# A change to a kernel

A Trainium2 kernel in raw Bass. Each change is traced through the code before it is run; then its result is given, and at the end why.

## The inputs

From the reference program:

~~~python
kernel_name = 'mk_adaln_d1_jaxref_r2_1c199f'
~~~

The reference program's inputs, by name, type and shape:

~~~text
L0_attn_x: float32 [1, 8192, 512]
L0_attn_Wq: float32 [1024, 512]
L0_attn_Wk: float32 [1024, 512]
L0_attn_Wv: float32 [1024, 512]
L0_attn_Wo: float32 [512, 1024]
L0_attn_Wg: float32 [1024, 512]
L0_attn_Wog: float32 [1024, 512]
L0_attn_Wd: float32 [16, 512]
L0_attn_bd: float32 [16]
L0_attn_norm_w: float32 [1024]
L0_ffn_W_r: float32 [512, 512]
L0_ffn_W_k: float32 [512, 512]
L0_ffn_W_v: float32 [512, 512]
L0_ffn_mu_r: float32 [512]
L0_ffn_mu_k: float32 [512]
L0_c: float32 [1, 512]
L0_wmod: float32 [512, 3072]
~~~

## The kernel

This version passes the check below. Parts that the changes do not touch are left out, as marked.

~~~python
from contextlib import ExitStack
import concourse.bass as bass
from concourse import mybir
F32 = mybir.dt.float32
F32R = mybir.dt.float32r
ALU = mybir.AluOpType
ACT = mybir.ActivationFunctionType
P = 128
DM = 512
HID = 1024
H = 16
DH = HID // H
TOK = 8192
CH = 128
NC = 2
T = NC * CH
NT = TOK // T
KD = DM // P
NP = HID // P
# ... lines 20 to 22 left out
def hold(eng, sem, value):
    if isinstance(value, int) and value <= 0:
        return
    eng.wait_ge(sem, value)
# ... lines 27 to 38 left out
def prepare(nc, t, jobs, name, norm=None, x_first=None, first=None):
    NS, NB = 4, 4
    is_mod = [len(job) == 2 for job in jobs]
    before = lambda flags, n: sum(flags[:n])
    banks_before = lambda n: 4 * (n - before(is_mod, n))
    with ExitStack() as ctx:
        stage = [ctx.enter_context(nc.sbuf_tensor(f"{name}_stage{n}", [P, 4, 512], F32)) for n in range(NS)]
        sums = ctx.enter_context(nc.sbuf_tensor(f"{name}_sums", [P, 2, 512], F32))
        bank = [ctx.enter_context(nc.psum_tensor(f"{name}_ps{n}", [P, 512], F32)) for n in range(NB)]
# ... lines 48 to 112 left out
        def _(pool):
            if first:
                pool.wait_ge(s["filled"], 1)
                one = t["ones"][:, :]
                nc.gpsimd.affine_select(out=t["ident"][:, :], in_=one, compare_op=ALU.is_equal, fill=0.0, base=0,
                                        pattern=[[-1, P]], channel_multiplier=1)
                nc.gpsimd.affine_select(out=t["upto"][:, :], in_=one, compare_op=ALU.is_ge, fill=0.0, base=0,
                                        pattern=[[1, P]], channel_multiplier=-1)
                nc.gpsimd.affine_select(out=t["after"][:, :], in_=one, compare_op=ALU.is_gt, fill=0.0, base=0,
                                        pattern=[[-1, P]], channel_multiplier=1).then_inc(s["masks"], 1)
# ... lines 123 to 143 left out
        def _(dve):
# ... lines 145 to 150 left out
                nc.vector.tensor_scalar(silu[:, 1, :], silu[:, 0, :], 1.0, None, ALU.add).then_inc(s["one"], 1)
# ... lines 152 to 163 left out
            for n, job in enumerate(jobs):
# ... lines 165 to 182 left out
                if is_mod[n]:
                    m = before(is_mod, n)
                    dve.wait_ge(loaded[n % NS], 16 * (n // NS + 1))
                    for k in range(KD):
                        rows, weight = stage[n % NS][:, k, :], t["silu_c"][:, k:k + 1]
# ... lines 188 to 191 left out
                        else:
                            dve.wait_ge(s["sum"], KD * m + k)
                            nc.vector.scalar_tensor_tensor(out=sums[:, m % 2, :], in0=rows, scalar=weight, in1=sums[:, m % 2, :],
                                                           op0=ALU.mult, op1=ALU.add).then_inc(s["sum"], 1)
# ... lines 196 to 224 left out
def weight_steps(nc, t, jobs, s, loaded, stage, scaled, bank):
    NS, NB = len(stage), len(bank)
# ... lines 227 to 235 left out
        earlier = [m for m in range(n) if scales[m]]
# ... lines 237 to 255 left out
    def round_hi(act, n):
        for k, (hi, _, col_scale) in enumerate(jobs[n][2]):
# ... lines 258 to 262 left out
            if col_scale is None:
                nc.scalar.copy(hi, src[:, :]).then_inc(s["hi"], 1)
            else:
                nc.scalar.activation(hi, src[:, :], ACT.Copy, scale=col_scale).then_inc(s["hi"], 1)
    def rest_lo(dve, n):
        for k, (hi, lo, col_scale) in enumerate(jobs[n][2]):
# ... lines 269 to 272 left out
            else:
                nc.vector.scalar_tensor_tensor(out=lo, in0=src[:, :], scalar=col_scale, in1=hi.bitcast(F32),
                                               op0=ALU.mult, op1=ALU.subtract).then_inc(s["lo"], 1)
# ... lines 276 to 278 left out
USES = [(kind, b) for b in range(4) for kind in KINDS] + [("v", b) for b in range(4)]
# ... lines 280 to 284 left out
def attention_pass(nc, t, W, norm, h_parts, next_jobs, stage, h_next, h_loaded, wmod_v, x_v, o_v, h_v, cum_v, cum_b):
    with ExitStack() as ctx:
        def sb(name, shape, dt=F32):
            return ctx.enter_context(nc.sbuf_tensor(name, shape, dt))
# ... lines 289 to 291 left out
        hT, h_hi, h_lo = h_parts
        q = sb("q", [P, NP, T])
# ... lines 294 to 306 stand in the diff
        gate = sb("gate", [P, 2, T])
# ... lines 308 to 327 stand in the diff
        s.update(norm["s"])
        store = [ctx.enter_context(nc.semaphore(f"a_store{n}")) for n in range(2)]
        spread = [ctx.enter_context(nc.semaphore(f"a_spread{n}")) for n in range(4)]
        grow = [ctx.enter_context(nc.semaphore(f"a_grow{n}")) for n in range(2)]
        w_bank = [psJ[0], psJ[1], *(psT[:, n:n + 2, :].rearrange("p k t -> p (k t)") for n in (0, 2))]
# ... lines 333 to 337 left out
        def evacuated(eng, i, u):
# ... lines 339 to 342 left out
            kind, b = USES[u]
            if kind == "k":
                hold(eng, s["k"], NP * i + b + 1)
            else:
                hold(eng, s["by_act"], NA * i + BY_ACT.index(USES[u]) + 1)
        def proj_done(i, use):
# ... lines 349 to 359 stand in the diff
                         cum_b[i, 1, 2 * p:2 * p + 2, :].unsqueeze(1).to_broadcast([2, DH, T])
                         ).then_inc(grow[p % 2], 16)
        m_buffer = [m_rows, cum_rows[:, :, :, :].rearrange("p a b t -> p a (b t)")]
# ... lines 363 to 366 left out
        def store_o(sp, j, p):
            sp.wait_ge(s["o"], NP * j + p + 1)
            sp.dma_start(o_v[j, :, p, :, :], o[:, p % 2, :, :]).then_inc(store[p % 2], 16)
        def sp_tile(sp, i, gla, proj, prep, opens=False):
            j = i - 1
            for p in range(NP):
# ... lines 373 to 378 left out
                if gla and p + 4 < NP:
                    spread_rows(sp, j, p + 4)
                if gla and p + 2 < NP:
                    grow_rows(sp, j, p + 2)
# ... lines 383 to 389 stand in the diff
                        grow_rows(sp, i, pair)
                if gla and (p > 0 or not opens):
# ... lines 392 to 399 left out
                if not proj and p == 7:
                    for part, h in enumerate(h_next):
# ... lines 402 to 408 stand in the diff
                        sp.dma_start(h_v[i, :, part, :, :], h[:, :, :].bitcast(F32)).then_inc(s["h_kept"], 16)
        @block.sync
        def _(sp):
# ... lines 412 to 421 left out
            sp_tile(sp, NT, True, False, 0)
            store_o(sp, NT - 1, NP - 1)
# ... lines 424 to 436 stand in the diff
                    wh, wl = (a[:, k, at:at + n] for a in W["v0" if b < 4 else "v1"])
                    last = three_passes(nc, bank[:, 0:n], hh, hl, wh, wl, k == 0, k == KD - 1)
                else:
                    wh, wl = (a[:, k, b * P:(b + 1) * P] for a in W[kind])
                    last = three_passes(nc, bank[:, 0:T], wh, wl, h_hi[:, k, :], h_lo[:, k, :], k == 0, k == KD - 1)
                if k == 0 and turns_decay:
                    nc.tensor.transpose(psN, w_new[:, 0:2, :].rearrange("p a b -> p (a b)"),
                                        t["ident"][:, :]).then_inc(s["n_turned"], 1)
            last.then_inc(s["proj"], 1)
        def turn_x(pe, n):
            pe.wait_ge(s["xn"], NC * (n + 1))
            hold(pe, s["hT"], KD * n)
            hold(pe, s["w_new"], n - 1)
            for k in range(KD):
                for c in range(NC):
# ... lines 452 to 476 stand in the diff
            for b in range(KD):
                last = nc.tensor.matmul(psM[:, b:b + 1], m_sums[:, b * P:(b + 1) * P], t["ones"][:, 0:1],
                                        start=True, stop=True)
            last.then_inc(s["m_read"], 1)
        def pe_tile(pe, i, gla, proj, prep, opens=False):
            j = i - 1
            for p in range(NP):
# ... lines 484 to 488 left out
                if gla:
                    pe.wait_ge(s["k"], n + 1)
                    hold(pe, s["prob"], n)
                    for c in range(NC):
                        last = nc.tensor.transpose(psX[:, c, :], kg[:, p, c * CH:(c + 1) * CH], t["ident"][:, :])
                    last.then_inc(s["kT"], 1)
# ... lines 495 to 534 stand in the diff
                    turn_w(pe, p - 2)
                if p == 0 and gla:
                    project(j, "v", 5, pe)
                if p > 0 and proj:
                    project(i, "q", p - 1, pe)
                    if p == 6:
                        pe.wait_ge(s["w_new"], i + 1)
# ... lines 542 to 551 left out
        def _(pe):
# ... lines 553 to 555 left out
            with pe.Fori(2, NT - 2) as i:
                pe_tile(pe, i, True, True, 2)
            pe_tile(pe, NT - 2, True, True, 1)
# ... lines 559 to 566 stand in the diff
                act.wait_ge(s["xT"], KD * n + 2 * (k // 2) + 2)
                nc.scalar.activation(hT[:, k, :], psT[:, k, :], ACT.Identity, bias=t["mod"][:, SA, k:k + 1],
                                     scale=t["ca1"][:, k:k + 1]).then_inc(s["hT"], 1)
        def round_h(act, i):
# ... lines 571 to 573 left out
            for k in range(KD):
                nc.scalar.copy(h_hi[:, k, :], hT[:, k, :]).then_inc(s["h_hi"], 1)
        def copy_v(act, i, b):
# ... lines 577 to 586 left out
            last.then_inc(s["by_act"], 1)
        def copy_g(act, i, b):
            act.wait_ge(s["proj"], proj_done(i, ("g", b)))
            hold(act, s["k"], NP * i + b - 1)
            nc.scalar.activation(gate[:, b % 2, :], psJ[USES.index(("g", b)) % 2][:, 0:T], ACT.Tanh,
                                 scale=0.5).then_inc(s["by_act"], 1)
        def softplus(act, i):
            act.wait_ge(s["softin"], i + 1)
            nc.scalar.activation(zt[:, 0, :, :], zt[:, 2, :, :], ACT.Exp).then_inc(s["e1"], 1)
            act.wait_ge(s["e1"], i + 1)
            nc.scalar.activation(zt[:, 2, :, :], zt[:, 0, :, :], ACT.Ln, bias=1.0).then_inc(s["l"], 1)
        def copy_q(act, i, b):
            act.wait_ge(s["proj"], proj_done(i, ("q", b)))
            hold(act, s["score"], NP * (i - 1) + b + 1)
            hold(act, s["qg"], NP * (i - 1) + b + 1)
            nc.scalar.copy(q[:, b, :], psJ[USES.index(("q", b)) % 2][:, 0:T]).then_inc(s["by_act"], 1)
        def turn_decay(act, i):
# ... lines 604 to 610 stand in the diff
            hold(act, s["state"], n + 1 - NP)
            hold(act, s["gla"], n - 1)
            nc.scalar.copy(held[:, p % 2, :], state[:, p, :]).then_inc(s["held"], 1)
# ... lines 614 to 620 stand in the diff
                n = NP * j + p
                if gla:
                    act.wait_ge(s["mask"], n + 1)
                    hold(act, s["gla"], n - 1)
                    if p == 0:
# ... lines 626 to 632 stand in the diff
                    if p == 6 and proj:
                        turn_decay(act, i)
                    if p == 1:
# ... lines 636 to 663 left out
        def _(act):
            affine_h(act, 0)
            act.wait_ge(s["zero"], 1)
# ... lines 667 to 675 left out
        def norm_stats(dve, n):
# ... lines 677 to 686 left out
            nc.vector.tensor_scalar(var_eps[:, :], mv[:, :, 1], LN_EPS, None, ALU.add).then_inc(s["var_eps"], 1)
        def norm_x(dve, n):
            dve.wait_ge(s["rstd"], n + 1)
            for c in range(NC):
                nc.vector.tensor_scalar(x[:, c, :], x[:, c, :], mv[:, c, 0:1], rstd[:, c:c + 1], ALU.subtract,
                                        ALU.mult).then_inc(s["xn"], 1)
# ... lines 693 to 696 left out
        def gate_k(dve, i, b):
            dve.wait_ge(s["by_act"], act_done(i, ("g", b)))
            dve.wait_ge(s["proj"], proj_done(i, ("k", b)))
            hold(dve, s["score"], NP * (i - 1) + b + 1)
            nc.vector.scalar_tensor_tensor(out=kg[:, b, :], in0=gate[:, b % 2, :], scalar=1.0,
                                           in1=psJ[USES.index(("k", b)) % 2][:, 0:T], op0=ALU.add,
                                           op1=ALU.mult).then_inc(s["k"], 1)
        def grow_q(dve, j, p):
            n = NP * j + p
# ... lines 706 to 713 stand in the diff
            for k in range(KD):
                rows, weight = m_buffer[m % 2][:, k, :], t["silu_c"][:, k:k + 1]
                if k == 0:
                    nc.vector.tensor_scalar(m_sums[:, :], rows, weight, None, ALU.mult).then_inc(s["m_sum"], 1)
                else:
                    dve.wait_ge(s["m_sum"], KD * m + k)
                    nc.vector.scalar_tensor_tensor(out=m_sums[:, :], in0=rows, scalar=weight, in1=m_sums[:, :],
                                                   op0=ALU.mult, op1=ALU.add).then_inc(s["m_sum"], 1)
        def keep_mod(dve, m):
            v, g = MODS[m], t["mod"][:, MODS[m], :]
            dve.wait_ge(s["m_read"], m + 1)
            nc.vector.tensor_copy(g, psM).then_inc(s["m_out"], 1)
            dve.wait_ge(s["m_out"], m + 1)
            if v == CB:
                nc.vector.tensor_scalar(t["cb1"][:, :], g, 1.0, None, ALU.add)
            if v in (GA, GB):
                nc.vector.tensor_scalar(sign[:, 0, :], g, 0.0, 2.0, ALU.is_ge, ALU.mult)
                nc.vector.scalar_tensor_tensor(out=sign[:, 1, :], in0=g, scalar=-1.0, in1=g, op0=ALU.mult,
                                               op1=ALU.max).then_inc(s["gate"], 1)
                dve.wait_ge(s["gate"], 3 * m + 1)
                nc.vector.tensor_scalar(sign[:, 2, :], sign[:, 1, :], 0.25, None, ALU.max)
                nc.vector.tensor_scalar(sign[:, 3, :], sign[:, 0, :], -1.0, None, ALU.add).then_inc(s["gate"], 1)
                dve.wait_ge(s["gate"], 3 * m + 2)
                nc.vector.tensor_tensor(t["ga" if v == GA else "gb"][:, :], sign[:, 2, :], sign[:, 3, :],
                                        ALU.mult).then_inc(s["gate"], 1)
                dve.wait_ge(s["gate"], 3 * m + 3)
        def dve_tile(dve, i, gla, proj, prep, opens=False):
            j = i - 1
            for p in range(NP):
                n = NP * j + p
                if not gla and p - 1 in MOD_STEPS:
                    keep_mod(dve, MOD_STEPS.index(p - 1))
                if not gla and p in MOD_STEPS:
                    weigh_mod(dve, MOD_STEPS.index(p))
                if p == 5 and proj:
                    dve.wait_ge(s["by_act"], act_done(i, ("v", 3)))
                    nc.vector.tensor_tensor(zt[:, 1, :, :], zt[:, 0, :, :],
                                            t["bd"][:, :].unsqueeze(1).to_broadcast([P, NC, H]),
                                            ALU.add).then_inc(s["zb"], 1)
                    dve.wait_ge(s["zb"], i + 1)
                    nc.vector.scalar_tensor_tensor(out=zt[:, 2, :, :], in0=zt[:, 1, :, :], scalar=-1.0,
                                                   in1=zt[:, 1, :, :], op0=ALU.mult, op1=ALU.min).then_inc(s["softin"], 1)
                if gla:
                    if p == 0:
                        dve.wait_ge(s["cur"], i)
                    dve.wait_ge(s["kT"], n + 1)
                    hold(dve, s["inc"], n)
                    nc.vector.tensor_tensor(
                        kw[:, :, :].rearrange("p c (h d) -> p c h d", h=2),
                        psX.rearrange("p c (h d) -> p c h d", h=2),
                        w_cur[:, 2, :, 2 * p:2 * p + 2].unsqueeze(3).to_broadcast([P, NC, 2, DH]),
                        ALU.mult).then_inc(s["kw"], 1)
                    grow_q(dve, j, p)
                    if not proj and p >= 3:
# ... lines 768 to 781 stand in the diff
                if p == 5 and proj:
                    dve.wait_ge(s["l"], i + 1)
# ... lines 784 to 794 stand in the diff
                    norm_x(dve, i + 1)
                if p == 4 and prep > 1:
                    norm_stats(dve, i + 2)
                if p == 5 and prep > 1:
# ... lines 799 to 801 left out
            if proj:
                dve.wait_ge(s["w_new"], i + 1)
# ... lines 804 to 815 stand in the diff
            dve_tile(dve, 1, True, True, 2, True)
            with dve.Fori(2, NT - 2) as i:
                dve_tile(dve, i, True, True, 2)
            dve_tile(dve, NT - 2, True, True, 1)
            dve_tile(dve, NT - 1, True, True, 0)
            dve_tile(dve, NT, True, False, 0)
            for n in (NW - 2, NW - 1):
                rest_w(dve, n)
# ... lines 824 to 841 stand in the diff
                    rsqrt(pool, i + 1)
                if p == 4 and prep > 1:
# ... lines 844 to 857 stand in the diff
            return ctx.enter_context(nc.sbuf_tensor(name, shape, dt))
        def ps(name, shape):
# ... lines 860 to 886 left out
        psT = ps("psT2", [P, KD, T])
# ... lines 888 to 890 left out
        psK = psW + psG
        s = signals(nc, ctx, "b", "xb ol og sg sq sum4 sum2 sum1 ss ve3 rstd3 z zh zl wo x1 "
                 "st2 mv2 ve2 rstd2 xn2 xT2 h2 prev mixr xr_hi xr prevk mixk xk_hi xk last rr rs kt relu k2 ka_hi ka "
                 "kv fin1 fin keep store zero")
        s["hl"] = h_loaded
        block = ctx.enter_context(nc.Block())
        def load_h(sp, i):
            for part, h in enumerate((h_hi, h_lo)):
# ... lines 899 to 908 stand in the diff
                hold(sp, s["keep"], i)
                sp.dma_start(x1[:, :, :], x_v[i]).then_inc(s["xb"], 16)
            if prep:
# ... lines 912 to 936 left out
        def rows_product(bank, a_hi, a_lo, w, c, half, blocks, ready=()):
            for k in range(blocks):
                for at, eng, sem, value in ready:
# ... lines 940 to 949 left out
        def pe_tile(pe, i, att, ffn, prep, behind=False):
# ... lines 951 to 968 left out
            if att:
# ... lines 970 to 972 left out
                    last = nc.tensor.matmul(psR[0][:, c:c + 1], sq[:, 0, c * CH:(c + 1) * CH], t["ones"][:, 0:1],
                                            start=True, stop=True)
                last.then_inc(s["ss"], 1)
                hold(pe, s["relu"], KD * j)
                for c in range(NC):
                    ready = [(2 * n, pe, s["zl"], 4 * i + n + 1) for n in range(4)]
                    rows_product(psW[c], z_hi, z_lo, W["o"], c, 0, NP, ready if c == 0 else ()).then_inc(s["wo"], 1)
# ... lines 980 to 986 left out
            if ffn:
# ... lines 988 to 997 left out
                for c in range(NC):
                    ready = [(k, pe, s["ka"], KD * j + k + 1) for k in range(KD)]
                    rows_product(psR[c], ra_hi, ra_lo, W["v2"], c, 0, KD, ready if c == 0 else ()).then_inc(s["kv"], 1)
# ... lines 1001 to 1092 left out
        def dve_tile(dve, i, att, ffn, prep):
            j = i - 1
            if att:
                dve.wait_ge(s["sq"], 2 * (i + 1))
                for n in range(4):
                    cols = o[:, 2 * n:2 * n + 2, :]
                    dve.wait_ge(s["sg"], 4 * i + n + 1)
                    nc.vector.tensor_tensor(cols, cols, og[:, n % 2, :, :], ALU.mult).then_inc(s["z"], 1)
# ... lines 1101 to 1104 left out
                nc.vector.tensor_scalar(var_eps[:, 1, :], psR[0][:, 0:NC], 1.0 / HID, RMS_EPS, ALU.mult,
                                        ALU.add).then_inc(s["ve3"], 1)
            if ffn:
# ... lines 1108 to 1114 left out
                nc.vector.tensor_copy(h2[:, :, 0:1], h2[:, :, T:T + 1]).then_inc(s["last"], 1)
            if att:
                dve.wait_ge(s["rstd3"], i + 1)
                dve.wait_ge(s["xb"], 16 * (i + 1))
                for c in range(NC):
                    dve.wait_ge(s["wo"], NC * i + c + 1)
                    nc.vector.scalar_tensor_tensor(out=x1[:, c, :], in0=psW[c][:, :], scalar=rstd[:, 1, c:c + 1],
                                                   in1=x1[:, c, :], op0=ALU.mult, op1=ALU.add).then_inc(s["x1"], 1)
# ... lines 1123 to 1134 left out
            if ffn:
                for c in range(NC):
                    dve.wait_ge(s["kv"], NC * j + c + 1)
                    nc.vector.tensor_tensor(r[:, c, :], psR[c][:, :], r[:, c, :], ALU.mult).then_inc(s["fin1"], 1)
                    dve.wait_ge(s["fin1"], NC * j + c + 1)
                    nc.vector.tensor_tensor(r[:, c, :], x1_old[:, c, :], r[:, c, :], ALU.add).then_inc(s["fin"], 1)
# ... lines 1141 to 1144 left out
        def _(dve):
            nc.vector.memset(h2[:, :, 0:1], 0.0).then_inc(s["zero"], 1)
            dve.wait_ge(s["zero"], 1)
# ... lines 1148 to 1154 left out
        def rsqrt(pool, which, n, ready, done):
            pool.wait_ge(ready, n + 1)
            nc.gpsimd.tensor_tensor(rstd[:, which, :], var_eps[:, which, :], t["minus_half"][:, 0:NC],
                                    ALU.pow).then_inc(done, 1)
        def pool_tile(pool, i, att, ffn, prep):
            if att:
                pool.wait_ge(s["sq"], 2 * (i + 1))
                nc.gpsimd.tensor_tensor(sq[:, 0:4, :], sq[:, 0:4, :], sq[:, 4:8, :], ALU.add).then_inc(s["sum4"], 1)
                pool.wait_ge(s["sum4"], i + 1)
                nc.gpsimd.tensor_tensor(sq[:, 0:2, :], sq[:, 0:2, :], sq[:, 2:4, :], ALU.add).then_inc(s["sum2"], 1)
                pool.wait_ge(s["sum2"], i + 1)
                nc.gpsimd.tensor_tensor(sq[:, 0, :], sq[:, 0, :], sq[:, 1, :], ALU.add).then_inc(s["sum1"], 1)
                rsqrt(pool, 1, i, s["ve3"], s["rstd3"])
                rsqrt(pool, 0, i, s["ve2"], s["rstd2"])
        @block.gpsimd
        def _(pool):
            pool_tile(pool, 0, True, False, True)
            pool_tile(pool, 1, True, True, True)
            with pool.Fori(2, NT - 1) as i:
                pool_tile(pool, i, True, True, True)
            pool_tile(pool, NT - 1, True, True, False)
def adaln_gla_block(nc, x, wq, wk, wv, wo, wg, wog, wd, bd, norm_w, w_r, w_k, w_v, mu_r, mu_k, c, wmod, out):
# ... lines 1177 to 1185 stand in the diff
    with ExitStack() as ctx:
        t = {}
        for name, shape, dt in (
            ("ones", [P, P], F32), ("ident", [P, P], F32), ("upto", [P, P], F32), ("after", [P, P], F32),
# ... lines 1190 to 1201 left out
        def rows(w, n):
            return w.rearrange("(n r p) d -> n p r d", r=4, p=P)[n]
        with ExitStack() as first:
            W = {name: pair(first, name, KD, HID) for name in "qgk"}
# ... lines 1206 to 1213 left out
            for name, w in (("q", wq), ("g", wg), ("k", wk), ("v", wv)):
                for n in range(2):
                    half = t["half"][:, 0:1] if name == "k" else None
                    into, at = (W[f"v{n}"], 0) if name == "v" else (W[name], n * 512)
# ... lines 1218 to 1222 left out
        with ExitStack() as second:
# ... lines 1224 to 1239 left out
            with ExitStack() as between:
                stage = [between.enter_context(nc.sbuf_tensor(f"w_stage{n}", [P, 4, 512], F32)) for n in range(3)]
# ... lines 1242 to 1262 left out
~~~

## The check

Each version is built for the chip and then run in the instruction-level simulator with its race detector on. The run must end, and the outputs must be finite and agree with the reference within bounds. A version can fail by a data race, a semaphore race, a deadlock, NaN or inf, wrong values, a read of memory that it has not written, or a refusal by the build. The simulator fills memory that was never written with NaN and refuses most reads of bytes that still belong to an earlier tile.

## Change 1, to the kernel above

~~~diff
--- before.py
+++ after.py
@@ -294,13 +294,13 @@
         kg = sb("kg", [P, NP, T])
         v = sb("v", [P, NC, HID])
         o = sb("o", [P, 2, NC, CH])
-        prob = sb("prob", [P, 2, 4, CH])
+        prob = sb("prob", [P, 2, 4, DH])
         g_raw = sb("g_raw", [P, NC * H])
         sb("q_filler", [P, 16])
         cum_rows = sb("cum_rows", [P, 4, 4, CH])
         state = sb("state", [P, NP, DH])
         held = sb("held", [P, 2, DH])
-        mid = sb("mid", [P, 2, DH])
+        mid = sb("mid", [P, 2, 3, DH])
         kw = sb("kw", [P, NC, P])
         qg = sb("qg", [P, 2, T])
         grown = sb("grown", [P, 2, T])
@@ -308,20 +308,23 @@
         stats, mv, var_eps, rstd = (norm[part][:, 0] for part in ("stats", "mv", "var_eps", "rstd"))
         zt = sb("zt", [P, 3, NC, H])
         cum_out = sb("cum_out", [2 * NC * H, CH])
-        w_new = sb("w_new", [P, 4, NC * H])
+        w_new = sb("w_new", [P, 5, NC * H])
         w_cur = sb("w_cur", [P, 3, NC, H])
-        w_all = sb("w_all", [P, NC, NP])
+        w_all = sb("w_all", [P, NC, 2, NP])
+        g_half = sb("g_half", [P, 2, NC * H])
+        later = sb("later", [P, DH])
         tick = sb("tick", [P, 2])
         m_rows = sb("m_rows", [P, KD, 512])
         m_sums = sb("m_sums", [P, 512])
         sign = sb("sign", [P, 4, KD])
         psB = ps("psB", [P, 2, 4, CH])
-        psS, psX, psK = psB[:, :, 0:2, :], psB[:, 0, 2:4, :], psB[:, 1, 2:4, 0:DH]
+        psS, psX = psB[:, :, 0, :], psB[:, 0, 2:4, :]
+        psK = psB[:, :, 1, :].rearrange("p b (c d) -> p b c d", c=NC)
         psP = ps("psP", [P, 2, 4, CH])
         psO, psN = psP[:, :, 0, :], psP[0:2 * NC * H, 0, 1, :]
         psJ = [ps(f"psJ{n}", [P, 512]) for n in range(2)]
         psT = ps("psT", [P, KD, T])
-        psC = psT[:, 1, NC * H:4 * NC * H]
+        psC = psT[:, 1, NC * H:5 * NC * H]
         psM = psP[:, 1, 2, 0:KD]
         s = signals(nc, ctx, "a", "xT hT h_hi h_lo h_kept zb softin e1 l soft g_raw cum w_new n_turned n_out n_rows "
                  "m_sum m_read m_out gate cur proj by_act k e mask score prob kT kw inc mid state held qg gla o zero")
@@ -349,11 +352,14 @@
             return NU * i + USES.index(use) + 1
         def act_done(i, use):
             return NA * i + BY_ACT.index(use) + 1
+        def rows_of(p):
+            return cum_rows[:, p % 4, 0:2, :]
         def spread_rows(sp, i, p):
             hold(sp, s["e"], NP * i + p - 3)
-            sp.dma_start(cum_rows[:, p % 4, :, :].rearrange("p (h c) t -> p h (c t)", h=2),
-                         cum_b[i, 0, 2 * p:2 * p + 2, :].unsqueeze(0).to_broadcast([P, 2, T])
-                         ).then_inc(spread[p % 4], 16)
+            for b in range(2):
+                sp.dma_start(rows_of(p)[b * DH:(b + 1) * DH, :, :],
+                             cum_b[i, 0, 2 * p:2 * p + 2, b * CH:(b + 1) * CH].unsqueeze(0).to_broadcast([DH, 2, CH])
+                             ).then_inc(spread[p % 4], 16)
         def grow_rows(sp, i, p):
             hold(sp, s["qg"], NP * i + p - 1)
             sp.dma_start(grown[:, p % 2, :],
@@ -383,7 +389,7 @@
                 if p == 7 and not gla:
                     sp.wait_ge(s["m_sum"], KD * len(MODS))
                 if p == 7 and proj:
-                    sp.wait_ge(s["n_rows"], 16 * (i + 1))
+                    sp.wait_ge(s["n_rows"], 32 * (i + 1))
                     for pair in range(4):
                         spread_rows(sp, i, pair)
                     for pair in range(2):
@@ -402,7 +408,8 @@
                         sp.dma_start(h[:, :, :].bitcast(F32), h_v[0, :, part, :, :]).then_inc(h_loaded, 16)
                 if p == 6 and proj:
                     sp.wait_ge(s["n_out"], i + 1)
-                    sp.dma_start(cum_v[i], cum_out[:, :]).then_inc(s["n_rows"], 16)
+                    for b in range(2):
+                        sp.dma_start(cum_v[i, :, b, :, :], cum_out[:, b * DH:(b + 1) * DH]).then_inc(s["n_rows"], 16)
                 if p == 0 and proj:
                     sp.wait_ge(s["h_lo"], KD * (i + 1))
                     for part, h in enumerate((h_hi, h_lo)):
@@ -424,13 +431,15 @@
             for n in range(2):
                 sp.wait_ge(store[n], 16 * NP // 2 * NT)
             sp.wait_ge(s["h_kept"], 32 * NT)
-        def project(i, kind, b, pe, turns_decay=False):
+        def project(i, kind, b, pe, turns_decay=False, ready=None):
             u = USES.index((kind, b))
             bank = psJ[u % 2]
             evacuated(pe, i, u - 2)
             for k in range(KD):
                 if u == 0:
                     pe.wait_ge(s["h_lo"], KD * i + k + 1)
+                if ready and k == KD - 1:
+                    ready()
                 if kind == "v":
                     c, at, n = (b // 2, b % 2 * VZ, VZ) if b < 4 else (b - 4, 0, 512)
                     hh, hl = (a[:, k, c * CH:(c + 1) * CH] for a in (h_hi, h_lo))
@@ -452,25 +461,35 @@
                     last = nc.tensor.transpose(psT[:, k, c * CH:(c + 1) * CH], x[:, c, k * P:(k + 1) * P],
                                                t["ident"][:, :])
                 last.then_inc(s["xT"], 1)
-        def weigh_v(pe, n, p):
+        def o_ready(pe, n):
             pe.wait_ge(s["prob"], n + 1)
-            pe.wait_ge(s["mid"], n + 1)
+            pe.wait_ge(s["mid"], 3 * (n + 1))
             pe.wait_ge(s["held"], n + 1)
             pe.wait_ge(s["qg"], n + 1)
             hold(pe, s["o"], n)
-            for c in range(NC):
-                for h in range(2):
-                    side = (h + c) % 2
-                    nc.tensor.matmul(psO[side * DH:(side + 1) * DH, h, :], v[:, c, p * P + h * DH:p * P + (h + 1) * DH],
-                                     prob[:, p % 2, 2 * h + c, :], start=True, stop=False, tile_position=(0, side * DH))
-        def add_held(pe, p):
-            for c, s_in in enumerate((held, mid)):
-                for h in range(2):
-                    r, side = slice(h * DH, (h + 1) * DH), (h + c) % 2
-                    last = nc.tensor.matmul(psO[side * DH:(side + 1) * DH, h, :], s_in[r, p % 2, :],
-                                            qg[r, p % 2, c * CH:(c + 1) * CH], start=False, stop=True,
-                                            tile_position=(h * DH, side * DH))
-            last.then_inc(s["gla"], 1)
+        def kv_ready(pe, j, p):
+            n = NP * j + p
+            pe.wait_ge(s["kw"], n + 1)
+            hold(pe, s["state"], n)
+            pe.wait_ge(s["by_act"], act_done(j, ("q", p)))
+            pe.wait_ge(s["by_act"], act_done(j, ("v", 5 if p > 3 else 3)))
+        def weigh_v(pe, p):
+            for h in range(2):
+                for b in range(2):
+                    for c in range(NC):
+                        nc.tensor.matmul(psO[c * DH:(c + 1) * DH, b, h * DH:(h + 1) * DH],
+                                         v[b * DH:(b + 1) * DH, c, p * P + h * DH:p * P + (h + 1) * DH],
+                                         prob[b * DH:(b + 1) * DH, p % 2, 2 * h + c, :], start=h == 0, stop=False,
+                                         tile_position=(b * DH, c * DH))
+        def add_held(pe, p, cross):
+            for h in range(2):
+                b, r = (h + cross) % 2, slice(h * DH, (h + 1) * DH)
+                for c in range(NC):
+                    s_in = mid[r, p % 2, 2 * c + b - 1, :] if c or b else held[r, p % 2, :]
+                    last = nc.tensor.matmul(psO[c * DH:(c + 1) * DH, b, r], s_in,
+                                            qg[r, p % 2, c * CH + b * DH:c * CH + (b + 1) * DH], start=False, stop=cross == 1,
+                                            tile_position=(h * DH, c * DH))
+            return last
         def finish_mod(pe, m):
             pe.wait_ge(s["m_sum"], KD * (m + 1))
             hold(pe, s["m_out"], m)
@@ -495,40 +514,47 @@
                 if p == 6 and proj:
                     pe.wait_ge(s["g_raw"], i + 1)
                     pe.wait_ge(s["hT"], KD * (i + 2 if prep else i + 1))
-                    for n3, m in enumerate(("upto", "after", "ones")):
-                        last = nc.tensor.matmul(psC[:, n3 * NC * H:(n3 + 1) * NC * H], t[m][:, :], g_raw[:, :],
-                                                start=True, stop=True)
+                    for n3, m in enumerate(("upto", "after")):
+                        nc.tensor.matmul(psC[:, n3 * NC * H:(n3 + 1) * NC * H], t[m][:, :], g_raw[:, :],
+                                         start=True, stop=True)
+                    last = nc.tensor.matmul(psC[:, 2 * NC * H:4 * NC * H], t["ones"][:, :],
+                                            g_half[:, :, :].rearrange("p b n -> p (b n)"), start=True, stop=True)
                     last.then_inc(s["cum"], 1)
-                if p == 0 and gla:
-                    project(j, "v", 4, pe)
-                if p > 0 and proj:
-                    project(i, "g", p - 1, pe)
-                if gla:
-                    if p > 0 or not opens:
+                follows = p > 0 or not opens
+                def ready():
+                    if follows:
                         if p == 7 and proj:
                             pe.wait_ge(s["n_out"], i + 1)
-                        weigh_v(pe, n - 1, (p - 1) % NP)
-                    pe.wait_ge(s["kw"], n + 1)
-                    hold(pe, s["state"], n)
-                    pe.wait_ge(s["by_act"], act_done(j, ("q", p)))
-                    pe.wait_ge(s["by_act"], act_done(j, ("v", 5 if p > 3 else 3)))
+                        o_ready(pe, n - 1)
+                    kv_ready(pe, j, p)
+                if p == 0 and gla:
+                    project(j, "v", 4, pe, ready=ready)
+                elif proj and p > 0:
+                    project(i, "g", p - 1, pe, ready=ready if gla else None)
+                elif gla:
+                    ready()
+                if gla:
+                    if follows:
+                        weigh_v(pe, (p - 1) % NP)
+                        add_held(pe, (p - 1) % NP, 0)
                     for c in range(NC):
-                        for h in range(2):
-                            r = slice(h * DH, (h + 1) * DH)
-                            last = nc.tensor.matmul(psK[r, c, :], kw[:, c, r],
-                                                    v[:, c, p * P + h * DH:p * P + (h + 1) * DH],
-                                                    start=True, stop=True, tile_position=(0, h * DH))
+                        for b in range(2):
+                            for h in range(2):
+                                r, rows = slice(h * DH, (h + 1) * DH), slice(b * DH, (b + 1) * DH)
+                                last = nc.tensor.matmul(psK[r, b, c, :], kw[rows, c, r],
+                                                        v[rows, c, p * P + h * DH:p * P + (h + 1) * DH],
+                                                        start=True, stop=True, tile_position=(b * DH, h * DH))
                     last.then_inc(s["inc"], 1)
                     for c in range(NC):
                         for b in range(2):
                             for h in range(2):
                                 r, rows = slice(h * DH, (h + 1) * DH), slice(b * DH, (b + 1) * DH)
-                                last = nc.tensor.matmul(psS[rows, h, c, :], kg[r, p, c * CH + b * DH:c * CH + (b + 1) * DH],
-                                                        q[r, p, c * CH:(c + 1) * CH], start=True, stop=True,
-                                                        tile_position=(h * DH, b * DH))
+                                at = slice(c * CH + b * DH, c * CH + (b + 1) * DH)
+                                last = nc.tensor.matmul(psS[rows, h, c * DH:(c + 1) * DH], kg[r, p, at], q[r, p, at],
+                                                        start=True, stop=True, tile_position=(h * DH, b * DH))
                     last.then_inc(s["score"], 1)
-                    if p > 0 or not opens:
-                        add_held(pe, (p - 1) % NP)
+                    if follows:
+                        add_held(pe, (p - 1) % NP, 1).then_inc(s["gla"], 1)
                 if not proj and p == 2:
                     pe.wait_ge(s["by_act"], NA * NT)
                 if not proj and p >= 2:
@@ -559,8 +585,10 @@
             pe_tile(pe, NT - 1, True, True, 0)
             pe_tile(pe, NT, True, False, 0)
             turn_w(pe, NW - 1)
-            weigh_v(pe, NP * NT - 1, NP - 1)
-            add_held(pe, NP - 1)
+            o_ready(pe, NP * NT - 1)
+            weigh_v(pe, NP - 1)
+            add_held(pe, NP - 1, 0)
+            add_held(pe, NP - 1, 1).then_inc(s["gla"], 1)
         def affine_h(act, n):
             hold(act, s["h_lo"], KD * n)
             for k in range(KD):
@@ -604,7 +632,7 @@
             act.wait_ge(s["cum"], i + 1)
             hold(act, s["cur"], i)
             nc.scalar.activation(w_new[:, 0, :], psC[:, 0:NC * H], ACT.Copy, scale=-1.0)
-            nc.scalar.activation(w_new[:, 1:4, :], psC.rearrange("p (a b) -> p a b", a=3),
+            nc.scalar.activation(w_new[:, 1:5, :], psC.rearrange("p (a b) -> p a b", a=4),
                                  ACT.Exp).then_inc(s["w_new"], 1)
         def keep_state(act, j, p):
             n = NP * j + p
@@ -614,7 +642,8 @@
         def copy_o(act, n, p, j):
             act.wait_ge(s["gla"], n + 1)
             hold(act, store[p % 2], 16 * (NP // 2 * j + p // 2))
-            nc.scalar.copy(o[:, p % 2, :, :], psO[:, :, :]).then_inc(s["o"], 1)
+            nc.scalar.copy(o[:, p % 2, :, :].rearrange("p h (b t) -> p b h t", b=2),
+                           psO.rearrange("p b (h t) -> p b h t", h=2)).then_inc(s["o"], 1)
         def act_tile(act, i, gla, proj, prep, opens=False):
             j = i - 1
             for p in range(NP):
@@ -626,7 +655,7 @@
                         act.wait_ge(s["cur"], i)
                     for c in range(NC):
                         for h in range(2):
-                            last = nc.scalar.activation(prob[:, p % 2, 2 * h + c, :], cum_rows[:, p % 4, 2 * h + c, :], ACT.Exp,
+                            last = nc.scalar.activation(prob[:, p % 2, 2 * h + c, :], rows_of(p)[:, h, c * DH:(c + 1) * DH], ACT.Exp,
                                                         bias=w_cur[:, 0, c, 2 * p + h:2 * p + h + 1], scale=-1.0)
                     last.then_inc(s["e"], 1)
                     keep_state(act, j, p)
@@ -706,8 +735,9 @@
             dve.wait_ge(s["by_act"], act_done(j, ("q", p)))
             dve.wait_ge(grow[p % 2], 16 * (NP // 2 * j + p // 2 + 1))
             hold(dve, s["gla"], n - 1)
-            nc.vector.tensor_tensor(qg[:, p % 2, :], q[:, p, :], grown[:, p % 2, :],
-                                    ALU.mult).then_inc(s["qg"], 1)
+            nc.vector.tensor_tensor(qg[:, p % 2, :].rearrange("p (c b t) -> p c b t", b=2, c=NC),
+                                    q[:, p, :].rearrange("p (c b t) -> p c b t", b=2, c=NC), grown[:, p % 2, :].rearrange(
+                "p (b c t) -> p c b t", b=2, c=NC), ALU.mult).then_inc(s["qg"], 1)
         def weigh_mod(dve, m):
             dve.wait_ge(m_loaded[m % 2], 16 * (m // 2 + 1))
             hold(dve, s["m_read"], m)
@@ -768,14 +798,17 @@
                         rest_w(dve, p - 3)
                     dve.wait_ge(s["score"], n + 1)
                     dve.wait_ge(s["held"], n + 1)
-                    nc.vector.scalar_tensor_tensor(out=mid[:, p % 2, :], in0=state[:, p, :], scalar=w_all[:, 0, p:p + 1],
-                                                   in1=psK[:, 0, :], op0=ALU.mult, op1=ALU.add).then_inc(s["mid"], 1)
-                    dve.wait_ge(s["mid"], n + 1)
-                    nc.vector.scalar_tensor_tensor(out=state[:, p, :], in0=mid[:, p % 2, :], scalar=w_all[:, 1, p:p + 1],
-                                                   in1=psK[:, 1, :], op0=ALU.mult, op1=ALU.add).then_inc(s["state"], 1)
+                    for m in range(4):
+                        c, b = m // 2, m % 2
+                        if m:
+                            dve.wait_ge(s["mid"], 3 * n + m)
+                        into, done = (mid[:, p % 2, m, :], s["mid"]) if m < 3 else (state[:, p, :], s["state"])
+                        nc.vector.scalar_tensor_tensor(out=into, in0=mid[:, p % 2, m - 1, :] if m else state[:, p, :],
+                                                       scalar=w_all[:, c, b, p:p + 1], in1=psK[:, b, c, :], op0=ALU.mult,
+                                                       op1=ALU.add).then_inc(done, 1)
                     dve.wait_ge(s["e"], n + 1)
-                    nc.vector.tensor_tensor(prob[:, p % 2, :, :].rearrange("p (h c) t -> p h c t", h=2),
-                                            prob[:, p % 2, :, :].rearrange("p (h c) t -> p h c t", h=2), psS, ALU.mult).then_inc(s["prob"], 1)
+                    pr = prob[:, p % 2, :, :].rearrange("p (h c) t -> p h (c t)", h=2)
+                    nc.vector.tensor_tensor(pr, pr, psS, ALU.mult).then_inc(s["prob"], 1)
                 if p == 0 and proj:
                     for k in range(KD):
                         rest_h(dve, i, k)
@@ -784,11 +817,15 @@
                     nc.vector.scalar_tensor_tensor(out=zt[:, 0, :, :], in0=zt[:, 1, :, :], scalar=0.0, in1=zt[:, 2, :, :],
                                                    op0=ALU.max, op1=ALU.add).then_inc(s["soft"], 1)
                     dve.wait_ge(s["soft"], i + 1)
+                    for b in range(2):
+                        rows = slice(b * DH, (b + 1) * DH)
+                        nc.vector.tensor_scalar(g_half[rows, b, :].rearrange("p (h c) -> p c h", c=NC), zt[rows, 0, :, :],
+                                                -1.0, None, ALU.mult)
                     nc.vector.tensor_scalar(g_raw[:, :].rearrange("p (h c) -> p c h", c=NC), zt[:, 0, :, :], -1.0, None,
                                             ALU.mult).then_inc(s["g_raw"], 1)
                 if p == 6 and proj:
                     dve.wait_ge(s["n_turned"], i + 1)
-                    hold(dve, s["n_rows"], 16 * i)
+                    hold(dve, s["n_rows"], 32 * i)
                     nc.vector.tensor_copy(cum_out[:, :], psN).then_inc(s["n_out"], 1)
                 if p == 0 and not gla:
                     norm_stats(dve, i + 1)
@@ -804,12 +841,18 @@
                 hold(dve, s["state"], NP * i)
                 for h in range(2):
                     r = slice(h * DH, (h + 1) * DH)
-                    nc.vector.tensor_copy(w_all[r, :, :],
-                                          w_new[r, 3, :].rearrange("p (b h c) -> p h c b", c=NC, h=2)[:, h, :, :])
+                    nc.vector.tensor_copy(w_all[r, :, :, :],
+                                          w_new[r, 3:5, :].rearrange("p b (g h c) -> p h c b g", c=NC, h=2)[:, h, :, :, :])
                 nc.vector.tensor_copy(w_cur[:, :, :, :], w_new[:, 0:3, :].rearrange("p a (h c) -> p a c h", c=NC)).then_inc(s["cur"], 1)
                 gate_k(dve, i, NP - 1)
         @block.vector
         def _(dve):
+            nc.vector.memset(g_half[:, :, :], 0.0)
+            nc.vector.memset(t["upto"][0:DH, DH:P], 0.0)
+            nc.vector.memset(t["after"][DH:P, 0:DH], 0.0)
+            for b in range(2):
+                rows = slice(b * DH, (b + 1) * DH)
+                nc.vector.tensor_scalar(later[rows, :], t["upto"][rows, rows], -1.0, -1.0e30, ALU.add, ALU.mult)
             nc.vector.memset(state[:, :, :], 0.0).then_inc(s["zero"], 1)
             dve.wait_ge(s["zero"], 1)
             dve_tile(dve, 0, False, True, 2)
@@ -824,18 +867,18 @@
         def rsqrt(pool, n):
             pool.wait_ge(s["var_eps"], n + 1)
             nc.gpsimd.tensor_tensor(rstd[:, :], var_eps[:, :], t["minus_half"][:, 0:NC], ALU.pow).then_inc(s["rstd"], 1)
-        def mask_rows(pool, i, p, fill):
-            pool.wait_ge(spread[p % 4], 16 * (NP // 4 * i + p // 4 + 1))
+        def mask_rows(pool, i, p):
+            pool.wait_ge(spread[p % 4], 32 * (NP // 4 * i + p // 4 + 1))
             hold(pool, s["mask"], NP * i + p)
             nc.gpsimd.tensor_tensor(tick[:, 1:2], t["zeros"][:, :], t["zeros"][:, :], ALU.mult)
-            nc.gpsimd.affine_select(out=cum_rows[:, p % 4, :, :], in_=cum_rows[:, p % 4, :, :], compare_op=ALU.is_ge,
-                                    fill=fill, base=0, pattern=[[0, 4], [1, CH]],
-                                    channel_multiplier=-1).then_inc(s["mask"], 1)
-        def pool_tile(pool, i, gla, proj, prep, fill):
+            rows = rows_of(p).rearrange("p h (c t) -> p h c t", c=NC)
+            nc.gpsimd.tensor_tensor(rows, rows, later[:, :].unsqueeze(1).unsqueeze(1).to_broadcast([P, 2, NC, DH]),
+                                    ALU.add).then_inc(s["mask"], 1)
+        def pool_tile(pool, i, gla, proj, prep):
             j = i - 1
             for p in range(NP):
                 if gla:
-                    mask_rows(pool, j, p, fill)
+                    mask_rows(pool, j, p)
                 if not proj and 1 <= p <= NW and next_jobs[p - 1][1] is not None:
                     scale_w(pool, p - 1)
                 if p == 0 and not gla:
@@ -844,14 +887,14 @@
                     rsqrt(pool, i + 2)
         @block.gpsimd
         def _(pool):
-            far = pool.to_reg(1.0e30)
-            pool_tile(pool, 0, False, True, 2, far)
-            pool_tile(pool, 1, True, True, 2, far)
+            pool.wait_ge(s["zero"], 1)
+            pool_tile(pool, 0, False, True, 2)
+            pool_tile(pool, 1, True, True, 2)
             with pool.Fori(2, NT - 2) as i:
-                pool_tile(pool, i, True, True, 2, far)
-            pool_tile(pool, NT - 2, True, True, 1, far)
-            pool_tile(pool, NT - 1, True, True, 0, far)
-            pool_tile(pool, NT, True, False, 0, far)
+                pool_tile(pool, i, True, True, 2)
+            pool_tile(pool, NT - 2, True, True, 1)
+            pool_tile(pool, NT - 1, True, True, 0)
+            pool_tile(pool, NT, True, False, 0)
 def output_pass(nc, t, W, h_next, h_loaded, x_v, o_v, h_v, out_v):
     with ExitStack() as ctx:
         def sb(name, shape, dt=F32):
@@ -899,10 +942,9 @@
                 sp.dma_start(h[:, :, :].bitcast(F32), h_v[i, :, part, :, :]).then_inc(s["hl"], 16)
         def load_o(sp, i):
             for h in range(2):
-                for side in range(2):
-                    c = (h + side) % 2
+                for c in range(NC):
                     sp.dma_start(o[h * DH:(h + 1) * DH, :, c * CH:(c + 1) * CH],
-                                 o_v[i, side * DH:(side + 1) * DH, :, h, :]).then_inc(s["ol"], 16)
+                                 o_v[i, c * DH:(c + 1) * DH, :, h, :]).then_inc(s["ol"], 16)
         def sp_tile(sp, i, att, ffn, prep):
             j = i - 1
             if att:
@@ -1177,9 +1219,9 @@
     o_dram = nc.dram_tensor("o_dram", (NT, P, NP, T), F32).ap()
     x_v = x.rearrange("a (i c p) d -> (a i) p c d", c=NC, p=CH)
     out_v = out.rearrange("a (i c p) d -> (a i) p c d", c=NC, p=CH)
-    cum_dram = nc.dram_tensor("cum_dram", (NT, 2 * NC * H, CH), F32).ap()
-    cum_v = cum_dram
-    cum_b = cum_dram.rearrange("i (a h c) t -> i a h (c t)", a=2, c=NC)
+    cum_dram = nc.dram_tensor("cum_dram", (NT, 2 * H, T), F32).ap()
+    cum_v = cum_dram.rearrange("i (a c) (b d t) -> i a b c d t", c=1, b=2, d=NC)
+    cum_b = cum_dram.rearrange("i (a h) t -> i a h t", a=2)
     h_dram = nc.dram_tensor("h_dram", (NT, P, 2, KD * T), F32).ap()
     h_v = h_dram.rearrange("i p a (k t) -> i p a k t", k=KD)
     o_v = o_dram.rearrange("i p b (c t) -> i p b c t", c=NC)
~~~

### Trace

1. Hunks in order.
 - Buffers: `prob` halves; `mid` gets three slots; `w_new` has 5 rows; `w_all` gains a half index; `g_half` and `later` are new. `psS`, `psK`, `psC` are re-cut.
 - `rows_of` and `spread_rows`: two DMAs per slot. `n_rows`: 32 per tile.
 - `project` takes a `ready` callback. `weigh_v`/`add_held` run in 64-row tiles, with `o_ready` and `kv_ready`.
 - `pe_tile`: psC products, K and S products by half. The tail calls both `add_held` parts.
 - ACT: `w_new[:, 1:5]`, `copy_o` permuted, `prob` from `rows_of`.
 - DVE: `qg` permuted, four-step state chain, `g_half`, `w_all`, masks at the start.
 - Pool: add of `later` replaces `affine_select`.
 - `load_o` and the `cum_dram` views change.

2. Space. Bytes per partition: prob 4096 to 2048, mid 512 to 1536, w_new +128, w_all +64, g_half +256, later +256. Net is -320. psB and psP stay two banks each. psC is columns 32 to 160 of `psT[:, 1]`, inside its 256. No growth.

3. Do the masks mean the right thing? `upto[k,m]` is 1 for m >= k. Zeroing [0:64, 64:128] leaves cumulative sums inside each half. `after` is 1 for k > m; zeroing [64:128, 0:64] does likewise. `later` reads only the diagonal blocks, disjoint from the memsets, and becomes 0 where m >= k and 1e30 elsewhere. Pool first reads it after `pool.wait_ge(s["zero"], 1)`, incremented by a later DVE instruction of the strict FIFO. PE reads the masks after `g_raw`, later still. `g_half` rows outside half b stay at the memset zero, so `ones` times it gives half totals in psC 64:128. Closed.

4. Who writes each `w_new` row? Row 0 is -G, row 1 exp(G), row 2 exp(after), rows 3 and 4 exp of the half totals. `w_all[r]` takes "p b (g h c) -> p h c b g" at h: shape c, b, g, matching `w_all[:, c, b, p]`. DVE copies it with three free dims.

5. Decay round trip. `cum_out` has 64 rows in order (a, head, c). `cum_v[i, :, b, :, :]` is [32, 1, 2, 64], and row 2x+d lands at dram row x, half b, chunk d. The [64, 64] source has the same 4096 elements in that order. Is the differing rank a refusal? `spread_rows` puts half b on partitions 64b, as [64, 2, 128]. `grown` is (b c t) and is viewed as (c b t) to meet q. These agree.

6. Counts. n_rows: tile 0 gives 32, SP waits 32; tile i waits 32(i+1); DVE overwrites `cum_out` at 32i. spread: slot p%4 is used twice a tile; i=0,p=0 waits 32, p=4 waits 64, i=2,p=4 waits 192. The next DMA into a slot is held by e >= n-3, and e of n-4 follows its mask, so increments of two uses cannot mix. The Trainium skill warns about two DMAs in flight on one semaphore; here only the full total of both is awaited.

7. State chain. At n=0: m=0 writes mid slot 0 (mid=1); m=1 waits 1; m=2 waits 2; m=3 waits 3 and writes state. At n=9 the waits are 28, 29, 30. PE asks `3 * (n + 1)`. Overwrite of mid[p%2] against PE's read of n-2: `grow_q` before it holds gla at n-1. `add_held` uses index 2c+b-1: (0,1)->0, (1,0)->1, (1,1)->2, and held for (0,0). Correct.

8. exp(-(cum + later) + bias) is exp(G_t - G_s), or 0 where t < s. `weigh_v` gives psO[c, b, h]. Start at h=0 clears bank b over column tile c; h=1 then overwrites cleared bits. Each (b, h) block gets exactly one held product: (0,0),(1,1) at cross 0, the others at cross 1. `copy_o` stores h, (b t), and `load_o` reads chunk c from partitions c*64. Consistent.

9. psN's transpose sits in the p=6 k projection, after that step's cross 1; psO is not open then. At p=7, `ready` waits `n_out` before psO is written, so DVE's read of bank 0 is over.

10. PSUM banks in psB. psK now also lies in bank 0 with psX. PE writes psK after kw n+1, so DVE's psX read is finished. DVE reads psK after score n+1, when K and S writes are done. The next psX transposes hold prob at n, behind DVE's chain. Row tiles: psK row tile b goes to bank b, psS row tile h to bank h, so row tile 0 always writes bank 0 and row tile 1 bank 1. Closed.

11. Row tiles in psP. `weigh_v` and cross 0 keep row tile r in bank r. Cross 1 swaps them: row tile 0 writes bank 1. In the loop 8 K and 8 S products separate them. In the tail `add_held(pe, NP - 1, 0)` is followed at once by cross 1: (64,0) on bank 1, (64,64) on bank 1, then (0,0) on bank 1. The Trainium skill's PSUM page says two TensorE writes from different row tiles into one bank and quadrant at the same time collide. One matmul lies between the pair on quadrants 0 and 1. MATMULs start and end in order, but that does not exclude overlap. This stays open as a possible, not certain, fault; whether it is met depends on how their writes overlap.

12. Deadlock from early waits? At p, `project(i,"g",p-1)` waits before k=3 for kw n+1, state n, prob n, mid 3n, held n, qg n. All but kw belong to pair n-1. kw needs kT, issued before the projection, and DVE's step p-1. Only `gate_k` on DVE uses g, and it also needs k(p-1), which comes after `inc`; so it cannot precede kw. At p=0 v4 gates nothing there. At p=5 DVE needs v3, whose projection call is in left-out lines. `n_out` at p=7 comes from DVE step 6. No printed cycle.

13. Operands. The Pool add touches SBUF only, three free dims. DVE psK reads have one PSUM input. 64-partition slices begin at 0 or 64 on both sides.

14. Weighing: values, counts and slot reuse close. The riskiest new access is the tail's bank 1 write from row tile 0 just behind row tile 1; in-order PE issue is the only printed line for it. The forecast is a pass, with a bank conflict as the main alternative.

Verdict before the run: it passes the check (chance of passing: 72 in 100).

### Result

The version failed with a data race.

~~~text
PsumBankConflict: PSUM bank conflict (core 0): PE WRITE(psP) and the earlier PE WRITE(psP) both use PSUM bank 3, partitions 0-31, and nothing orders them: the earlier instruction is PE instruction #588 and engine PE is only synchronized with PE instructions through #565. PSUM collision: two Tensor Engine matmuls from different row tiles (stationary operands at SBUF partitions 64 and 0, tiling mode 64x64) write the same PSUM bank quadrant (partitions 0-63 and 0-63) without ordering. The PE array runs different row tiles of one tiling mode concurrently; on trn2 this is NRT error 1004 (PSUM_COLLISION) at 4 or more fp32 columns per matmul and silently wrong sums at 1-2 columns.
Prior Instruction I-1516 :  PE Matmult out=[dt.float32@psP_set+576:[[1024, 64], [1, 64]]] in=[dt.float32@qg_set+32832:[[512, 64], [1, 64]], dt.float32@mid_set+24576:[[384, 64], [1, 64]]] start_tensor_calc=False stop_tensor_calc=False tile_size=(64, 64) tile_position=(64, 0) 
Current Instruction I-1534 :  PE Matmult out=[dt.float32@psP_set+512:[[1024, 64], [1, 64]]] in=[dt.float32@qg_set+64:[[512, 64], [1, 64]], dt.float32@mid_set:[[384, 64], [1, 64]]] start_tensor_calc=False stop_tensor_calc=True tile_size=(64, 64) tile_position=(0, 0) 
~~~

## Trying a fix

Step 11 names this collision but excuses the loop; the message reports the loop. Prior I-1516 is `add_held` cross 0, h=1, b=1, c=0: row tile 64, `psP_set+576`, `mid_set+24576` (64*384). I-1534 is cross 1, h=0, b=1, c=0: row tile 0, `psP_set+512`. The distance 18 is one held product, 8 K, 8 S, then I-1534. Those 16 matmuls order nothing: PE is synchronized only through #565, before #588. The line `b, r = (h + cross) % 2, ...` swaps the banks. PE must wait for a completion later than cross 0. `s["inc"]`, on the last K product, is n + 1 there; waiting on it leaves S ahead of the wait. The tail has the same slip without K, so its cross 0 needs its own increment, number NP*NT + 1.

~~~diff
--- before.py
+++ after.py
@@ -555,4 +555,5 @@
                     last.then_inc(s["score"], 1)
                     if follows:
+                        pe.wait_ge(s["inc"], n + 1)
                         add_held(pe, (p - 1) % NP, 1).then_inc(s["gla"], 1)
                 if not proj and p == 2:
@@ -588,5 +589,6 @@
             o_ready(pe, NP * NT - 1)
             weigh_v(pe, NP - 1)
-            add_held(pe, NP - 1, 0)
+            add_held(pe, NP - 1, 0).then_inc(s["inc"], 1)
+            pe.wait_ge(s["inc"], NP * NT + 1)
             add_held(pe, NP - 1, 1).then_inc(s["gla"], 1)
         def affine_h(act, n):
~~~

Both waits follow an increment already issued by PE, so they add no deadlock. Matmuls complete in order, so `inc` covers cross 0. From cross 1 to the next `weigh_v`, `o` orders the banks. The tail's extra increment follows every one DVE's `hold(dve, s["inc"], n)` counts. No space changes. The main risk is a later fault hidden by this early stop, such as one in the new views or the decay round trip; a pass is more likely. Chance of passing: 77 in 100.

The patched version passed the check.

The run confirms the loop wait and the tail pair together; neither hunk was tested alone, and the patched version was not run on a chip. The patch cures the fault and keeps the swapped banks. The loop wait also covers the mirror pair on bank half 0. It orders a little more than the fault needs: cross 1 cannot start until the step's 8 K products have completed, though it has to wait only for cross 0. No further such pair shows in the printed lines.

## Why change 1 failed

The rule that decides the case is in the message and in the Trainium skill's PSUM page: software must synchronize writes from different row tiles of one tiling mode to one bank and quadrant. Matmuls queued between them do not do so; a wait on a completion does. Before the change, `add_held` wrote bank half h from row tile h, so no two row tiles of it shared a bank.

On a chip, not run: likely harm in the tail, where one matmul separates such a pair of 64-column writes; for the looped pair, whether they overlap is unsettled.

The trace in hindsight. Step 11 went wrong. It saw that "Cross 1 swaps them: row tile 0 writes bank 1", then let the loop go with "In the loop 8 K and 8 S products separate them". Distance in the queue was assumed to be an order. Program order of starts and ends does not make the earlier product end before the later one starts, and `ready()` runs before `weigh_v`, so no wait stood between the two `add_held` calls. Reading those lines for a completion wait would have shown it.

The tail suspicion was correct in its tiles and bank, yet left "open as a possible, not certain, fault". The missing synchronization is plain in the code for every pair, and only the overlap on a chip is a matter of timing. Step 14 then placed a pass above it, although the only line it could name for that write was in-order PE issue, which is not a completion wait. The patched version puts a wait on `s["inc"]` between the two calls in both places. The counts in steps 2, 6 and 7 recount correctly.

To carry over. When a matmul is re-tiled into row tiles, tabulate row tile against bank and quadrant for every write; a bank quadrant reached from two row tiles of one tiling mode needs a wait on completion or an explicit drain between them, and intervening matmuls do not count as one.
